# A change to a kernel

A Trainium2 kernel in raw Bass. Each change is traced through the code before it is run; then its result is given, and at the end why.

## The inputs

From the reference program:

~~~python
kernel_name = 'mk_adj_preln_d2_adj_r2_48e021'
~~~

The reference program's inputs, by name, type and shape:

~~~text
x: float32 [16, 512, 384]
adj: bool [16, 512, 512]
L0_gnn_Wq: float32 [384, 384]
L0_gnn_bq: float32 [384]
L0_gnn_Wk: float32 [384, 384]
L0_gnn_bk: float32 [384]
L0_gnn_Wv: float32 [384, 384]
L0_gnn_bv: float32 [384]
L0_gnn_Wf: float32 [384, 384]
L0_gnn_bf: float32 [384]
L1_gnn_W: float32 [12, 384, 32]
L1_gnn_b: float32 [32]
L1_gnn_w_src: float32 [12, 32, 1]
L1_gnn_w_dst: float32 [12, 32, 1]
L1_gnn_H_w: float32 [384, 384]
L1_gnn_H_b: float32 [384]
~~~

## The kernel

This version passes the check below. Parts that the changes do not touch are left out, as marked.

~~~python
from contextlib import ExitStack
import numpy as np
import concourse.bass as bass
from concourse import mybir
F32 = mybir.dt.float32
F32R = mybir.dt.float32r
BF16 = mybir.dt.bfloat16
U8 = mybir.dt.uint8
ALU = mybir.AluOpType
ACT = mybir.ActivationFunctionType
AX_X = mybir.AxisListType.X
START = 1
B, N, D = 16, 512, 384
P = 128
TT = N // P
FC = D // P
NH0, DH0 = 6, 64
NPAIR = NH0 // 2
NH1, DH1 = 12, 32
HG = P // DH1
NG = NH1 // HG
STEPS = NG * TT
EPS = 1e-5
NEG = 9000000000000000.0
SCALE = 1.0 / DH0 ** 0.5
LEAKY = 0.2
# ... lines 27 to 43 stand in the diff
    for _p in range(NPAIR):
        for _i in range(2):
            HOME["turn", _p, _t, _i] = _i
            HOME["s", _p, _t, _i] = 2 + 2 * ((_t + _p // 2) % 2) + _i
AHEAD = {"norm1": 2, "k": 2, "q": 1, "v": 1, "turn": 1, "s": 1}
# ... lines 49 to 52 left out
def both(name, p, t):
    return [(name, p, t, 0), (name, p, t, 1)]
def attention_order():
    order = []
    for p in range(NPAIR):
        for c in range(TT):
            order += both("turn", p, c)
            for tile in S_AFTER.get((p, c), ()):
                order += both("s", *tile)
            order += [("norm1", t) for t in NORM_AFTER.get((p, c), ())]
# ... lines 63 to 65 left out
            order += [("k", KEY_BEHIND[p])]
    return order
# ... lines 68 to 76 stand in the diff
TURN = LAYER2 + attention_order()
def ahead(name):
    return AHEAD.get(name[0], 0)
FIRST = [(0, x) for x in START_UP] + [(ahead(x) - 1, x) for x in attention_order()]
def place(g, *name):
    bank = HOME[name]
    first = [x for x in FIRST if HOME[x[1]] == bank]
    turn = [x for x in TURN if HOME[x] == bank]
    at = g - ahead(name)
# ... lines 86 to 96 left out
def build(nc, x, adj, wq, wk, wv, wf, w1, hw, bc, bf, hb, wsd, ident, pick_in, out):
    with ExitStack() as ctx:
        def sb(name, shape, dt=F32):
            return ctx.enter_context(nc.sbuf_tensor(name, shape, dt))
# ... lines 101 to 106 left out
        ident_f = sb("ident_f", [P, P])
# ... lines 108 to 112 left out
        x_in = sb("x_in", [P, TT, D])
# ... lines 114 to 116 left out
        hn = sb("hn", [P, TT, D])
        mask = sb("mask", [P, TT, N], BF16)
        adjT = sb("adjT", [P, TT, N], BF16)
        hT_hi = [sb("hT1_hi", [P, FC, N], F32R), sb("hT2_hi", [P, FC, N], F32R)]
        hT_lo = [sb("hT1_lo", [P, FC, N], F32R), sb("hT2_lo", [P, FC, N], F32R)]
# ... lines 122 to 132 left out
        v_tok = sb("v_tok", [P, TT, D])
        fin_g = sb("fin_g", [P, D])
        nmax = sb("nmax", [P, NPAIR, TT, 2])
        rsum = sb("rsum", [P, NPAIR, TT, 2])
        rinv = sb("rinv", [P, NPAIR, TT, 2])
        r_rows = sb("r_rows", [P, N], F32R)
        uq_rows = sb("uq_rows", [ROWS, N])
        dstat = sb("dstat", [ROWS, 4])
# ... lines 141 to 147 stand in the diff
            n = int(np.prod(shape))
# ... lines 149 to 155 stand in the diff
        pT_half = [view(4 * k, 2 * TT, 2, DH0) for k in range(2)]
        probs = [view(26 + 8 * i, TT, N) for i in range(4)]
        th = view(0, FC, N)
        numT = view(0, NG, N)
        denT = view(6, N)
        gate = view(8, TT, D)
        h_tok = view(14, TT, D)
        fin_q = view(14, TT, D)
        fin_f = view(20, TT, D)
# ... lines 165 to 170 left out
        feat = view(42, FC, N)
# ... lines 172 to 197 left out
        hi_ready = [sem("hi_ready0"), sem("hi_ready1")]
        xn_ready = sem("xn_ready")
        hn_ready = sem("hn_ready")
# ... lines 201 to 232 left out
        rden_ready = sem("rden_ready")
# ... lines 234 to 244 left out
        def bank_of(g, *name):
            return shared[HOME[name]]
        def mark_full(ins, g, *name):
            ins.then_inc(filled_sem[HOME[name]], 1)
        def mark_drained(ins, g, *name):
            ins.then_inc(drained_sem[HOME[name]], 1)
        def filled(eng, g, *name):
            bank, before = place(g, *name)
            eng.wait_ge(filled_sem[bank], before + 1)
        def drained(eng, g, *name):
            bank, before = place(g, *name)
            eng.wait_ge(drained_sem[bank], START + before + 1)
        def bank_free(eng, g, *name):
            bank, before = place(g, *name)
            eng.wait_ge(drained_sem[bank], START + before)
        def prime(eng, *sems):
            for s in sems:
                eng.sem_inc(s, START)
        def settle(eng):
# ... lines 264 to 269 stand in the diff
            def load_weights(*which):
                for n in which:
                    sp.dma_start(stage[n], w_dram[n].rearrange("(c p) n -> p c n", p=P)).then_inc(weight_in[n], 16)
            def load_x(b):
                sp.dma_start(x_in[:], x[b].rearrange("(t p) d -> p t d", p=P)).then_inc(x_loaded, 16)
# ... lines 275 to 278 left out
            def next_x(b):
                sp.wait_ge(hi_ready[0], (b + 1) * TT)
# ... lines 281 to 320 left out
        def _(pool):
# ... lines 322 to 324 left out
            nc.gpsimd.memset(u_den[:], 0.0).then_inc(pool_setup, 1)
            pool.wait_ge(pool_setup, 3)
            def make_mask(g, t):
# ... lines 328 to 330 left out
                ins = nc.gpsimd.tensor_scalar(mask[:, t], adj_u8[:, t], -NEG, NEG, ALU.mult, ALU.add)
                if t == TT - 1:
                    ins.then_inc(mask_ready, 1)
            def normalise(g, p, t):
                pool.wait_ge(rinv_ready, (g * NPAIR + p) * TT + t + 1)
                settle(pool)
                for i in range(2):
                    pr = probs[p % 2 * 2 + i][:, t]
                    nc.gpsimd.tensor_scalar(pr, pr, rinv[:, p, t, i:i + 1], 1.0,
                                            ALU.mult, ALU.mult).then_inc(probs_ready, 1)
# ... lines 341 to 346 left out
            def norm1(g):
                for t in range(TT):
                    pool.wait_ge(shift_ready[0], g * TT + t + 1)
                    settle(pool)
                    nc.gpsimd.tensor_scalar(x_in[:, t], x_in[:, t], rstd[:, 0, t:t + 1], shift[:, 0, t:t + 1],
                                            ALU.mult, ALU.add).then_inc(xn_ready, 1)
            def make_gate(b, t):
                pool.wait_ge(tanh_ready, b * TT + t + 1)
                settle(pool)
                nc.gpsimd.tensor_scalar(gate[:, t], gate[:, t], 0.5, 0.5, ALU.mult, ALU.add).then_inc(gate_ready, 1)
# ... lines 357 to 363 stand in the diff
            def last_edge(b, n):
                pool.wait_ge(max_ready, b * STEPS + n + 1)
                if n >= 3:
                    pool.wait_ge(agg_done, b * STEPS + n - 2)
                nc.gpsimd.tensor_tensor(edge_at(n, HG - 1), t_ring[:, n % 2], adjT[:, n % TT],
                                        ALU.mult).then_inc(last_edge_ready, 1)
            def add_out(b, t):
# ... lines 371 to 373 left out
                nc.gpsimd.tensor_tensor(fin_g[:], fin_q[:, t], gate[:, t], ALU.mult).then_inc(gated, 1)
# ... lines 375 to 393 left out
            def layer2(b, more, more2):
                root(b, 1)
                pool.wait_ge(hn_ready, (b + 1) * TT)
                for t in range(TT):
                    nc.gpsimd.tensor_tensor(xres[:, t], xres[:, t], hn[:, t], ALU.add).then_inc(resid_ready, 1)
# ... lines 399 to 403 left out
                for t in range(TT):
                    nc.gpsimd.tensor_scalar(hn[:, t], hn[:, t], 1.0, 1.0, ALU.add, ALU.mult).then_inc(h2p_ready, 1)
# ... lines 406 to 440 left out
        def _(act):
            prime(act, num_drained)
            def weight_high(n):
                act.wait_ge(weight_in[n], 16)
                nc.scalar.activation(w_hi[n][:], stage[n], ACT.Copy,
                                     scale=-SCALE if n == "wq" else 1.0).then_inc(split_hi, 1)
            def norm2(b, t):
# ... lines 448 to 459 stand in the diff
                nc.scalar.activation(qk_hi[:, w, p], bank_of(g, name, p)[:], ACT.Identity,
                                     bias=bias_c[:, w * NPAIR + p:w * NPAIR + p + 1]).then_inc(qk_high[name], 1)
            def value(g, t):
                filled(act, g, "v", t)
                mark_drained(nc.scalar.activation(v_tok[:, t], bank_of(g, "v", t)[:, 0:D], ACT.Copy), g, "v", t)
            def exps(g, p, t):
                for i in range(2):
                    n = tile_no(p, t, i)
                    drained(act, g, "s", p, t, i)
# ... lines 469 to 477 left out
            def pT_copy(b, p, c):
                filled(act, b, "turn", p, c, 1)
                mark_drained(nc.scalar.activation(
# ... lines 481 to 486 left out
            def adj_copy(b, c):
                filled(act, b, "adj", c)
                act.wait_ge(edge_ready, START + b * STEPS * (HG - 1))
                act.wait_ge(last_edge_ready, START + b * STEPS)
                mark_drained(nc.scalar.activation(adjT[:, c], bank_of(b, "adj", c)[:, 0:N // 2].bitcast(BF16),
                                                  ACT.Relu, scale=-1.0, bias=1.0), b, "adj", c)
            def elu(b, t):
                act.wait_ge(pos_ready, b * TT + t + 1)
                nc.scalar.activation(fin_f[:, t], fin_f[:, t], ACT.Exp).then_inc(elu_exp, 1)
            def tanh_gate(b, t):
                drained(act, b, "gate", t)
# ... lines 498 to 504 stand in the diff
                nc.scalar.activation(t_ring[:, n % 2], score[HG - 1][:], ACT.Relu, bias=nqT[:, c, h:h + 1]
                                     ).then_inc(relu_ready, 1)
                act.wait_ge(relu_ready, b * STEPS + n + 1)
                nc.scalar.activation(t_ring[:, n % 2], t_ring[:, n % 2], ACT.Identity,
                                     bias=uqT[:, c, DROW + h:DROW + h + 1]).then_inc(max_ready, 1)
            def sums_copy(b, g):
                act.wait_ge(agg_done, b * STEPS + (g + 1) * TT)
                if g == 1:
                    mark_drained(nc.scalar.activation(numT[:, g], bank_of(b, "num", 1)[:], ACT.Copy), b, "num", 1)
                else:
                    nc.scalar.activation(numT[:, g], acc[0][:], ACT.Copy).then_inc(num_drained, 1)
            def attention(g, more, fin):
# ... lines 517 to 520 left out
                exps(g, 1, 3)
                if fin:
# ... lines 523 to 530 stand in the diff
                    elu(g - 1, 1)
                exps(g, 2, 1)
# ... lines 533 to 536 left out
                exps(g, 2, 3)
                if fin:
# ... lines 539 to 546 stand in the diff
                pT_copy(g, 2, 0)
                ctx_high(g, 1)
# ... lines 549 to 558 left out
            def layer2(b, more):
                norm2(b, 0)
                norm2(b, 1)
                adj_copy(b, 0)
                adj_copy(b, 1)
                norm2(b, 2)
# ... lines 565 to 574 stand in the diff
                for c in range(FC):
                    filled(act, b, "feat", c)
                    ps = bank_of(b, "feat", c)
                    nc.scalar.activation(th[:, c], ps[:], ACT.Tanh).then_inc(th_ready, 1)
                    mark_drained(nc.scalar.activation(feat[:, c], ps[:], ACT.Identity,
                                                      bias=bias_c[:, 3 * NPAIR:3 * NPAIR + 1]), b, "feat", c)
                act.wait_ge(logits_b_full, b + 1)
                nc.scalar.activation(rows_b, acc[1][64:64 + ROWS], ACT.Copy).then_inc(logits_b_ready, 1)
# ... lines 583 to 590 stand in the diff
                                     scale=LEAKY - 1.0).then_inc(rows_ready, 1)
                act.wait_ge(logits_used, b + 1)
                nc.scalar.activation(r_full, x_rows, ACT.Exp, scale=1.0 - LEAKY)
                nc.scalar.activation(r_rows[0:NH1], x_rows, ACT.Exp, scale=1.0 - LEAKY).then_inc(rows_ready, 1)
                tanh_gate(b, 0)
# ... lines 596 to 624 stand in the diff
                for name in "kq":
                    qk_hi_copy(0, p, name)
            for t in range(TT):
                value(0, t)
# ... lines 629 to 644 left out
        def _(dve):
            prime(dve, diff_ready, edge_ready, *drained_sem)
            nc.vector.memset(r_rows[:].bitcast(F32), 0.0)
            def weight_low(n):
                i = names.index(n)
                dve.wait_ge(split_hi, i + 1)
                nc.vector.scalar_tensor_tensor(out=w_lo[n][:], in0=stage[n], scalar=-SCALE if n == "wq" else 1.0,
                                               in1=w_hi[n][:].bitcast(F32), op0=ALU.mult,
                                               op1=ALU.subtract).then_inc(split, 1)
            def tile_stats(g, k, t):
                nc.vector.bn_stats(stats[:, k, t], (xres if k else x_in)[:, t]).then_inc(stat_ready[k], 1)
            def mean(g, k, t):
                dve.wait_ge(stat_ready[k], g * TT + t + 1)
                settle(dve)
# ... lines 659 to 663 left out
            def shifts(g, k, t):
                dve.wait_ge(rstd_ready[k], g * TT + t + 1)
# ... lines 666 to 678 stand in the diff
                mark_drained(nc.vector.scalar_tensor_tensor(
                    out=qk_lo[:, w, p], in0=bank_of(g, name, p)[:],
                    scalar=bias_c[:, w * NPAIR + p:w * NPAIR + p + 1], in1=qk_hi[:, w, p].bitcast(F32),
                    op0=ALU.add, op1=ALU.subtract), g, name, p)
            def maxima(g, p, t):
                for i in range(2):
                    n = tile_no(p, t, i)
                    filled(dve, g, "s", p, t, i)
                    if n >= NSM:
                        dve.wait_ge(exp_ready, g * NS + n - NSM + 1)
                    else:
                        dve.wait_ge(exp_ready, g * NS)
                    settle(dve)
                    mark_drained(nc.vector.tensor_tensor_reduce(
                        sm[:, n % NSM], bank_of(g, "s", p, t, i)[:], mask[:, t], 1.0, 3.0e38,
                        ALU.add, ALU.min, nmax[:, p, t, i:i + 1]), g, "s", p, t, i)
            def inverse(g, p, t):
                dve.wait_ge(exp_ready, g * NS + tile_no(p, t, 1) + 1)
                nc.vector.reciprocal(rinv[:, p, t], rsum[:, p, t]).then_inc(rinv_ready, 1)
            def pT_copy(b, p, c):
                filled(dve, b, "turn", p, c, 0)
                mark_drained(nc.vector.tensor_copy(
                    pT_half[c % 2][:, :, 0], bank_of(b, "turn", p, c, 0).rearrange("p (a n) -> p a n", n=DH0)),
                    b, "turn", p, c, 0)
            def ctx_low(b, p):
                dve.wait_ge(ctx_high_ready, b * NPAIR + p + 1)
                nc.vector.scalar_tensor_tensor(out=ctx_lo[:, p], in0=acc[p % 2][:],
                                               scalar=bias_c[:, 2 * NPAIR + p:2 * NPAIR + p + 1],
                                               in1=ctx_hi[:, p].bitcast(F32),
                                               op0=ALU.add, op1=ALU.subtract).then_inc(ctx_ready, 1)
            def residual(b, t):
# ... lines 710 to 712 left out
                mark_drained(nc.vector.tensor_tensor(xres[:, t], bank_of(b, "out", t)[:, 0:D], xb[:, t], ALU.add),
                             b, "out", t)
            def gate_sum(b, t):
# ... lines 716 to 718 left out
                mark_drained(nc.vector.tensor_tensor(gate[:, t], bank_of(b, "gate", t)[:, 0:D], bias_h[:], ALU.add),
                             b, "gate", t)
            def edges(b, n):
                g, c = n // TT, n % TT
                for j in range(HG - 1):
                    if c == 0:
# ... lines 725 to 747 stand in the diff
                dve.wait_ge(elu_exp, b * TT + t + 1)
                nc.vector.scalar_tensor_tensor(out=fin_q[:, t], in0=fin_f[:, t], scalar=1.0,
                                               in1=fin_q[:, t], op0=ALU.min, op1=ALU.add).then_inc(diff_ready, 1)
            def norm1(g):
# ... lines 752 to 755 left out
            def attention(g, more, fin):
# ... lines 757 to 762 left out
                maxima(g, 1, 3)
                if fin:
# ... lines 765 to 768 left out
                inverse(g, 1, 2)
                if fin:
# ... lines 771 to 778 stand in the diff
                    positive(g - 1, 1)
                maxima(g, 2, 1)
                pT_copy(g, 1, 0)
                inverse(g, 2, 0)
                if fin:
                    difference(g - 1, 1)
                maxima(g, 2, 2)
# ... lines 786 to 788 left out
                maxima(g, 2, 3)
                inverse(g, 2, 2)
                if fin:
                    positive(g - 1, 2)
                pT_copy(g, 1, 2)
                inverse(g, 2, 3)
# ... lines 795 to 804 stand in the diff
                if more:
                    qk_low(g + 1, 0, "k")
# ... lines 807 to 817 left out
            def norm2(b, more):
                for t in range(TT):
                    dve.wait_ge(xb_ready, b * TT + t + 1)
                    residual(b, t)
                    drained(dve, b, "out", t)
                    tile_stats(b, 1, t)
                    if t > 0:
                        shifts(b, 1, t - 1)
# ... lines 826 to 835 stand in the diff
            def layer2(b, more, more2):
                if more2:
                    norm1(b + 2)
# ... lines 839 to 841 left out
                settle(dve)
                rows = rows_s
# ... lines 844 to 846 left out
                nc.vector.tensor_reduce(dstat[DROW:ROWS, 0:1], rows[DROW:ROWS], AX_X, ALU.max).then_inc(dstat_step, 1)
                dve.wait_ge(dstat_step, s0 + 2)
                nc.vector.tensor_tensor(dstat[DROW:ROWS, 1:2], dstat[DROW:ROWS, 0:1], dstat[DROW:ROWS, 1:2],
                                        ALU.subtract).then_inc(dstat_step, 1)
                dve.wait_ge(dstat_step, s0 + 3)
                nc.vector.tensor_copy(dstat[0:NH1, 0:2], dstat[DROW:ROWS, 0:2]).then_inc(dstat_step, 1)
                nc.vector.tensor_scalar(dd_rows[DROW:ROWS], rows[DROW:ROWS], dstat[DROW:ROWS, 0:1], None,
                                        ALU.subtract).then_inc(dstat_step, 1)
                dve.wait_ge(dstat_step, s0 + 5)
                nc.vector.tensor_scalar(x_rows, rows[0:NH1], dstat[0:NH1, 0:1], dstat[0:NH1, 1:2],
# ... lines 857 to 859 left out
                filled(dve, b, "uq", 0)
# ... lines 861 to 867 stand in the diff
                                        ALU.subtract).then_inc(rlo_ready, 1)
                gate_sum(b, 2)
                drained(dve, b, "uq", 0)
# ... lines 871 to 876 left out
                if more:
                    dve.wait_ge(mask_ready, b + 2)
# ... lines 879 to 892 stand in the diff
                for t in range(TT):
                    step(0, 0, t)
            dve.wait_ge(consts_in, 16 * NCONST)
            nc.vector.tensor_copy(ident_b[:], ident_f[:])
            nc.vector.tensor_copy(pick[:], pick_stage)
            nc.vector.tensor_scalar(bias_c[:, 0:NPAIR], bias_c[:, 0:NPAIR], -SCALE, None,
                                    ALU.mult).then_inc(consts_ready, 1)
            dve.wait_ge(consts_ready, 1)
# ... lines 901 to 907 stand in the diff
                    qk_low(0, p, name)
            norm1(1)
            dve.wait_ge(mask_ready, 1)
            for t in range(TT):
                maxima(0, 0, t)
                if t > 0:
                    inverse(0, 0, t - 1)
# ... lines 915 to 937 left out
        def _(pe):
            pe.wait_ge(consts_in, 16 * NCONST)
            def three(ps, l_hi, l_lo, r_hi, r_lo):
                for c in range(FC):
                    for i, (l, r) in enumerate(((l_hi, r_hi), (l_hi, r_lo), (l_lo, r_hi))):
                        ins = nc.tensor.matmul(ps, l(c), r(c), start=(c == 0 and i == 0),
                                               stop=(c == FC - 1 and i == 2))
                return ins
            def cols(t, lo):
# ... lines 947 to 960 stand in the diff
                                whole(hT_hi[k]), whole(hT_lo[k])), g, name, c)
            def by_node(g, name, l_hi, l_lo, w, t):
                bank_free(pe, g, name, t)
                mark_full(three(bank_of(g, name, t)[:, 0:D], cols(l_hi, t * P), cols(l_lo, t * P), whole(w_hi[w]),
                                whole(w_lo[w])), g, name, t)
            def hT_ready(g, k):
                for t in range(TT):
                    drained(pe, g, ("norm1", "norm2")[k], t)
            def query_key(g, p, name):
                by_feature(g, name, "w" + name, 0, p)
            def values(g, t):
                by_node(g, "v", hT_hi[0], hT_lo[0], "wv", t)
            def scores(g, p, t):
                if t == 0:
                    drained(pe, g, "q", p)
                    drained(pe, g, "k", p)
                if p == 0 and t < 2 and not (isinstance(g, int) and g == 0):
                    if t == 0:
                        pe.wait_ge(edge_ready, START + g * STEPS * (HG - 1) - 1)
                    else:
                        pe.wait_ge(edge_ready, START + g * STEPS * (HG - 1))
                        pe.wait_ge(relu_ready, g * STEPS)
                for i in range(2):
                    bank_free(pe, g, "s", p, t, i)
                q = slice(t * P, (t + 1) * P)
                terms = ((qk_hi, qk_hi), (qk_lo, qk_hi), (qk_hi, qk_lo))
                for n, (l, r) in enumerate(terms):
                    for i in range(2):
                        rows = slice(i * DH0, (i + 1) * DH0)
                        ins = nc.tensor.matmul(bank_of(g, "s", p, t, i)[:], l[rows, 0, p, q], r[rows, 1, p],
                                               start=(n == 0), stop=(n == len(terms) - 1))
                        if n == len(terms) - 1:
                            mark_full(ins, g, "s", p, t, i)
            def turn_probs(b, p, c):
# ... lines 995 to 999 left out
                for i in range(2):
                    for t in range(TT):
                        for half in range(2):
                            rows = slice(half * DH0, (half + 1) * DH0)
                            at = (i * TT + t) * DH0
                            ins = nc.tensor.transpose(bank_of(b, "turn", p, c, half)[:, at:at + DH0],
# ... lines 1006 to 1009 left out
            def context(b, p, c):
# ... lines 1011 to 1014 left out
                for i in range(2):
                    drained(pe, b, "turn", p, c, i)
                for i in range(2):
                    f = (2 * p + i) * DH0
                    ins = nc.tensor.matmul(acc[p % 2][i * DH0:(i + 1) * DH0], v_tok[:, c, f:f + DH0],
                                           pT[c % 2][:, i], start=(c == 0), stop=(c == TT - 1))
                if c == TT - 1:
                    ins.then_inc(ctx_full, 1)
            def turn_adj(b, c):
                bank_free(pe, b, "adj", c)
                for t in range(TT):
                    ins = nc.tensor.transpose(bank_of(b, "adj", c)[:, t * P // 2:(t + 1) * P // 2].bitcast(BF16),
                                              mask[:, t, c * P:(c + 1) * P], ident_b[:])
                mark_full(ins, b, "adj", c)
            def gate_product(b, t):
                by_node(b, "gate", hT_hi[1], hT_lo[1], "hw", t)
            def logits(b, c):
                pe.wait_ge(th_ready, b * FC + c + 1)
                if c == 0:
                    pe.wait_ge(ctx_ready, b * NPAIR + 2)
                lo = 64 * (c % 2)
                ins = nc.tensor.matmul(acc[1][lo:lo + ROWS], wsd_f[:, c], th[:, c], start=(c < 2), stop=(c > 0),
# ... lines 1037 to 1048 stand in the diff
                        pe.wait_ge(edge_ready, START + b * STEPS * (HG - 1) + (g * TT - 1) * (HG - 1) + j + 1)
                    else:
# ... lines 1051 to 1057 stand in the diff
                g, c = n // TT, n % TT
                pe.wait_ge(edge_ready, START + b * STEPS * (HG - 1) + (n + 1) * (HG - 1))
# ... lines 1060 to 1064 left out
                num = bank_of(b, "num", 1) if g == 1 else acc[0]
                if c == 0 and g == 1:
                    bank_free(pe, b, "num", 1)
# ... lines 1068 to 1074 stand in the diff
                if g == 1 and c == TT - 1:
                    mark_full(ins, b, "num", 1)
                for j in range(HG):
                    ins = nc.tensor.matmul(acc[1][j * DH1:j * DH1 + NG], u_den[:, c, g, j],
# ... lines 1079 to 1094 stand in the diff
                        turn_probs(g, p, c)
                        for tile in S_AFTER.get((p, c), ()):
# ... lines 1097 to 1103 stand in the diff
                            context(g, p, c - 1)
                    context(g, p, TT - 1)
# ... lines 1106 to 1109 left out
            def layer2(b, more):
                pe.wait_ge(ctx_ready, (b + 1) * NPAIR)
                for t in range(TT):
# ... lines 1113 to 1124 stand in the diff
                for c in range(FC):
                    by_feature(b, "feat", "w1", 1, c)
                for c in range(FC):
# ... lines 1128 to 1135 stand in the diff
                bank_free(pe, b, "uq", 0)
                settle(pe)
                for c in range(TT):
                    ins = nc.tensor.transpose(bank_of(b, "uq", 0)[:, c * ROWS:(c + 1) * ROWS],
                                              uq_rows[:, c * P:(c + 1) * P], ident_f[0:ROWS, 0:ROWS])
                mark_full(ins, b, "uq", 0)
                gate_product(b, 2)
                pe.wait_ge(rlo_ready, b + 1)
# ... lines 1144 to 1149 stand in the diff
                    aggregate(b, n)
# ... lines 1151 to 1178 stand in the diff
                for name in "kq":
                    query_key(0, p, name)
            pe.wait_ge(split, 3)
            for t in range(TT):
                values(0, t)
            for t in range(TT):
                scores(0, 0, t)
# ... lines 1186 to 1231 left out
~~~

## The check

Each version is built for the chip and then run in the instruction-level simulator with its race detector on. The run must end, and the outputs must be finite and agree with the reference within bounds. A version can fail by a data race, a semaphore race, a deadlock, NaN or inf, wrong values, a read of memory that it has not written, or a refusal by the build. The simulator fills memory that was never written with NaN and refuses most reads of bytes that still belong to an earlier tile.

## Change 1, to the kernel above

~~~diff
--- before.py
+++ after.py
@@ -27,17 +27,20 @@
 DROW = 32
 ROWS = DROW + NH1
 NSM = 4
+TANH_AT = {2: 1, 3: 2, 6: 3}
 SPREADS = (3, 0, 1, 2)
+def head_of(g, j):
+    return j // 2 * 2 * NG + 2 * g + j % 2
 HOME = {
     ("k", 0): 2, ("k", 1): 3, ("k", 2): 5, ("q", 0): 1, ("q", 1): 4, ("q", 2): 1,
-    ("v", 0): 1, ("v", 1): 1, ("v", 2): 1, ("v", 3): 0,
+    ("v", 0): 0, ("v", 1): 1, ("v", 2): 0, ("v", 3): 1,
     ("out", 0): 3, ("out", 1): 4, ("out", 2): 5, ("out", 3): 0,
     ("adj", 0): 1, ("adj", 1): 2, ("adj", 2): 3, ("adj", 3): 4,
     ("norm2", 0): 5, ("norm2", 1): 0, ("norm2", 2): 2, ("norm2", 3): 3,
     ("feat", 0): 5, ("feat", 1): 0, ("feat", 2): 2,
     ("gate", 0): 0, ("gate", 1): 1, ("gate", 2): 0, ("gate", 3): 1,
     ("tok", 0): 3, ("tok", 1): 4, ("tok", 2): 5, ("tok", 3): 2, ("uq", 0): 5,
-    ("num", 1): 0, ("fin", 0): 0, ("fin", 1): 0, ("fin", 2): 1, ("fin", 3): 1,
+    ("num", 1): 0, ("fin", 0): 0, ("fin", 1): 1, ("fin", 2): 0, ("fin", 3): 1,
     ("norm1", 0): 2, ("norm1", 1): 3, ("norm1", 2): 4, ("norm1", 3): 5,
 }
 for _t in range(TT):
@@ -68,9 +71,9 @@
 LAYER2 = ([("out", t) for t in range(TT)] + [("adj", c) for c in range(TT)]
           + [("norm2", 0), ("norm2", 1), ("q", 0), ("norm2", 2), ("norm2", 3), ("q", 1),
              ("feat", 0), ("feat", 1), ("feat", 2), ("tok", 0), ("tok", 1), ("tok", 2), ("tok", 3),
-             ("gate", 0), ("gate", 1), ("uq", 0), ("gate", 2), ("gate", 3), ("q", 2), ("num", 1), ("v", 0)]
-          + both("s", 0, 0) + both("s", 0, 1) + [("v", 1), ("fin", 0)] + both("s", 0, 2) + [("v", 2), ("fin", 1)]
-          + both("s", 0, 3) + [("fin", 2), ("v", 3), ("fin", 3)] + both("s", 1, 0))
+             ("gate", 0), ("gate", 1), ("uq", 0), ("gate", 2), ("gate", 3), ("v", 0), ("q", 2), ("num", 1), ("v", 1)]
+          + both("s", 0, 0) + both("s", 0, 1) + [("fin", 0), ("fin", 1)] + both("s", 0, 2) + [("v", 2)]
+          + both("s", 0, 3) + [("v", 3), ("fin", 2), ("fin", 3)] + both("s", 1, 0))
 START_UP = ([("norm1", t) for t in range(TT)]
             + [("k", 0), ("q", 0), ("k", 1), ("q", 1), ("k", 2), ("q", 2), ("v", 0), ("v", 1), ("v", 2), ("v", 3)]
             + [x for t in range(TT) for x in both("s", 0, t)] + both("s", 1, 0))
@@ -141,7 +144,7 @@
         uqT = sb("uqT", [P, TT, ROWS])
         nqT = sb("nqT", [P, TT, NH1])
         u_den = sb("u_den", [P, TT, NG, HG, NG])
-        rden = sb("rden", [P, TT, NG, HG])
+        rden = sb("rden", [P, TT, NH1])
         KB = 256
         arena = sb("arena", [P, 58 * KB])
         def view(start_kb, *shape):
@@ -149,7 +152,7 @@
             v = arena[:, int(start_kb * KB):int(start_kb * KB) + n]
             if len(shape) == 1:
                 return v
-            names_ = "abc"[:len(shape)]
+            names_ = "abcd"[:len(shape)]
             return v.rearrange("p (%s) -> p %s" % (" ".join(names_), " ".join(names_)),
                                **{c: s for c, s in zip(names_, shape)})
         pT = [view(4 * k, 2, N) for k in range(2)]
@@ -264,6 +267,12 @@
             eng.sem_inc(waits_passed[eng.engine], 1)
         def tile_no(p, t, i):
             return (p * TT + t) * 2 + i
+        def halves(tensor, m):
+            pair, half = m // 2, m % 2
+            return tensor[:, :, pair * 2 * P:(pair + 1) * 2 * P].rearrange(
+                "p c (t h n) -> p t c h n", t=2, h=2)[:, :, :, half]
+        def turned(bank_, blocks):
+            return bank_[:, 0:2 * blocks * DH0].rearrange("p (t c n) -> p t c n", t=2, c=blocks)
         block = ctx.enter_context(nc.Block())
         @block.sync
         def _(sp):
@@ -357,7 +366,8 @@
             def times_u(b, c):
                 if c == 0:
                     drained(pool, b, "uq", 0)
-                drained(pool, b, "tok", c)
+                drained(pool, b, "tok", c // 2 * 2)
+                drained(pool, b, "tok", c // 2 * 2 + 1)
                 h = h_tok[:, c].rearrange("p (a e) -> p a e", a=NH1)
                 nc.gpsimd.tensor_tensor(h, h, uqT[:, c, 0:NH1].unsqueeze(2).to_broadcast([P, NH1, DH1]),
                                         ALU.mult).then_inc(hu_ready, 1)
@@ -448,12 +458,15 @@
                 act.wait_ge(shift_ready[1], b * TT + t + 1)
                 nc.scalar.activation(hn[:, t], xres[:, t], ACT.Relu,
                                      bias=shift[:, 1, t:t + 1], scale=rstd[:, 1, t:t + 1]).then_inc(hn_ready, 1)
-            def turned_high(g, k, t):
-                name = ("norm1", "norm2")[k]
-                filled(act, g, name, t)
-                nc.scalar.activation(hT_hi[k][:, :, t * P:(t + 1) * P],
-                                     bank_of(g, name, t)[:, 0:D].rearrange("p (c n) -> p c n", c=FC),
-                                     ACT.Relu).then_inc(hi_ready[k], 1)
+            def turned_high1(g, t):
+                filled(act, g, "norm1", t)
+                nc.scalar.activation(hT_hi[0][:, :, t * P:(t + 1) * P],
+                                     bank_of(g, "norm1", t)[:, 0:D].rearrange("p (c n) -> p c n", c=FC),
+                                     ACT.Relu).then_inc(hi_ready[0], 1)
+            def turned_high2(b, m):
+                filled(act, b, "norm2", m)
+                nc.scalar.activation(halves(hT_hi[1], m), turned(bank_of(b, "norm2", m), FC),
+                                     ACT.Copy).then_inc(hi_ready[1], 1)
             def qk_hi_copy(g, p, name):
                 w = "qk".index(name)
                 filled(act, g, name, p)
@@ -498,7 +511,7 @@
                 nc.scalar.activation(gate[:, t], gate[:, t], ACT.Tanh, scale=0.5).then_inc(tanh_ready, 1)
             def last_maxima(b, n):
                 g, c = n // TT, n % TT
-                h = g * HG + HG - 1
+                h = head_of(g, HG - 1)
                 if c == 0:
                     act.wait_ge(r_spread, b * NH1 + g * HG + SPREADS.index(HG - 1) + 1)
                 act.wait_ge(last_edge_ready, START + b * STEPS + max(n - 1, 0))
@@ -523,8 +536,8 @@
                     elu(g - 1, 0)
                 pT_copy(g, 0, 2)
                 if more:
-                    turned_high(g + 1, 0, 0)
-                    turned_high(g + 1, 0, 1)
+                    turned_high1(g + 1, 0)
+                    turned_high1(g + 1, 1)
                 pT_copy(g, 0, 3)
                 exps(g, 2, 0)
                 if fin:
@@ -539,8 +552,8 @@
                     elu(g - 1, 2)
                 pT_copy(g, 1, 2)
                 if more:
-                    turned_high(g + 1, 0, 2)
-                    turned_high(g + 1, 0, 3)
+                    turned_high1(g + 1, 2)
+                    turned_high1(g + 1, 3)
                 pT_copy(g, 1, 3)
                 if fin:
                     elu(g - 1, 3)
@@ -565,10 +578,10 @@
                 adj_copy(b, 2)
                 norm2(b, 3)
                 adj_copy(b, 3)
-                turned_high(b, 1, 0)
-                turned_high(b, 1, 1)
-                turned_high(b, 1, 2)
-                turned_high(b, 1, 3)
+                turned_high2(b, 0)
+                turned_high2(b, 1)
+                turned_high2(b, 2)
+                turned_high2(b, 3)
                 if more:
                     qk_hi_copy(b + 1, 0, "q")
                     qk_hi_copy(b + 1, 1, "q")
@@ -583,8 +596,9 @@
                 act.wait_ge(gated, START + b * TT)
                 for t in range(TT):
                     filled(act, b, "tok", t)
-                    mark_drained(nc.scalar.activation(h_tok[:, t], bank_of(b, "tok", t)[:, 0:D], ACT.Copy),
-                                 b, "tok", t)
+                    mark_drained(nc.scalar.activation(
+                        h_tok[:, t // 2 * 2:t // 2 * 2 + 2].rearrange("p t (c h n) -> p t c h n", c=FC, h=2)[:, :, :, t % 2],
+                        turned(bank_of(b, "tok", t), FC), ACT.Copy), b, "tok", t)
                 act.wait_ge(dstat_step, b * 5 + 5)
                 nc.scalar.activation(uq_rows[0:NH1], dd_rows[DROW:ROWS], ACT.Exp)
                 nc.scalar.activation(uq_rows[DROW:ROWS], dd_rows[DROW:ROWS], ACT.Exp,
@@ -596,29 +610,30 @@
                 drained(act, b, "uq", 0)
                 for n in range(STEPS):
                     last_maxima(b, n)
-                    if n < 3:
-                        tanh_gate(b, n + 1)
+                    if more and n == 1:
+                        value(b + 1, 0)
+                    if n in TANH_AT:
+                        tanh_gate(b, TANH_AT[n])
                     if more and n == 4:
                         qk_hi_copy(b + 1, 2, "q")
                     if n % TT == 1 and n > 1:
                         sums_copy(b, n // TT - 1)
                     if more and n == 8:
-                        value(b + 1, 0)
+                        value(b + 1, 1)
                 if more:
                     exps(b + 1, 0, 0)
                 sums_copy(b, NG - 1)
                 if more:
-                    value(b + 1, 1)
                     exps(b + 1, 0, 1)
                     value(b + 1, 2)
                     exps(b + 1, 0, 2)
+                    value(b + 1, 3)
                     exps(b + 1, 0, 3)
-                    value(b + 1, 3)
                     exps(b + 1, 1, 0)
             weight_high("wk")
             weight_high("wq")
             for t in range(TT):
-                turned_high(0, 0, t)
+                turned_high1(0, t)
             weight_high("wv")
             act.wait_ge(consts_ready, 1)
             for p in range(NPAIR):
@@ -666,13 +681,17 @@
                 nc.vector.scalar_tensor_tensor(out=shift[:, k, t:t + 1], in0=mv[:, k, t, 0:1], scalar=-1.0,
                                                in1=rstd[:, k, t:t + 1], op0=ALU.mult, op1=ALU.mult
                                                ).then_inc(shift_ready[k], 1)
-            def turned_low(g, k, t):
-                name = ("norm1", "norm2")[k]
-                dve.wait_ge(hi_ready[k], g * TT + t + 1)
-                s = slice(t * P, (t + 1) * P)
+            def turned_low1(g, t):
+                dve.wait_ge(hi_ready[0], g * TT + t + 1)
+                tile = slice(t * P, (t + 1) * P)
                 mark_drained(nc.vector.scalar_tensor_tensor(
-                    out=hT_lo[k][:, :, s], in0=bank_of(g, name, t)[:, 0:D].rearrange("p (c n) -> p c n", c=FC),
-                    scalar=0.0, in1=hT_hi[k][:, :, s].bitcast(F32), op0=ALU.max, op1=ALU.subtract), g, name, t)
+                    out=hT_lo[0][:, :, tile], in0=bank_of(g, "norm1", t)[:, 0:D].rearrange("p (c n) -> p c n", c=FC),
+                    scalar=0.0, in1=hT_hi[0][:, :, tile].bitcast(F32), op0=ALU.max, op1=ALU.subtract), g, "norm1", t)
+            def turned_low2(b, m):
+                dve.wait_ge(hi_ready[1], b * TT + m + 1)
+                mark_drained(nc.vector.tensor_tensor(
+                    halves(hT_lo[1], m), turned(bank_of(b, "norm2", m), FC), halves(hT_hi[1], m).bitcast(F32),
+                    ALU.subtract), b, "norm2", m)
             def qk_low(g, p, name):
                 w = "qk".index(name)
                 dve.wait_ge(qk_high[name], g * NPAIR + p + 1)
@@ -725,23 +744,26 @@
                         dve.wait_ge(r_spread, b * NH1 + g * HG + SPREADS.index(j) + 1)
                     if j == 0 and n >= 3:
                         dve.wait_ge(agg_done, b * STEPS + n - 2)
-                    q = DROW + g * HG + j
+                    q = DROW + head_of(g, j)
                     nc.vector.scalar_tensor_tensor(out=edge_at(n, j), in0=score[j][:],
                                                    scalar=uqT[:, c, q:q + 1], in1=adjT[:, c],
                                                    op0=ALU.max, op1=ALU.mult).then_inc(edge_ready, 1)
-            def inverse_den(b, t):
-                filled(dve, b, "fin", t)
-                nc.vector.reciprocal(rden[:, t], bank_of(b, "fin", t)[:, D:N].rearrange("p (j s) -> p s j", j=HG)
-                                     [:, 0:NG]).then_inc(rden_ready, 1)
-            def divide(b, t):
-                dve.wait_ge(rden_ready, b * TT + t + 1)
+            def inverse_den(b, m):
+                tiles, heads = slice(m // 2 * 2, m // 2 * 2 + 2), slice(m % 2 * 2 * NG, (m % 2 + 1) * 2 * NG)
+                filled(dve, b, "fin", m)
+                sums = turned(bank_of(b, "fin", m), NG + 1)[:, :, NG].rearrange("p t (j s) -> p t s j", j=2)
+                nc.vector.reciprocal(rden[:, tiles, heads].rearrange("p t (g j) -> p t g j", g=NG),
+                                     sums[:, :, 0:NG]).then_inc(rden_ready, 1)
+            def divide(b, m):
+                dve.wait_ge(rden_ready, b * TT + m + 1)
+                tiles, heads = slice(m // 2 * 2, m // 2 * 2 + 2), slice(m % 2 * 2 * NG, (m % 2 + 1) * 2 * NG)
                 mark_drained(nc.vector.tensor_tensor(
-                    fin_f[:, t].rearrange("p (a e) -> p a e", a=NH1),
-                    bank_of(b, "fin", t)[:, 0:D].rearrange("p (a e) -> p a e", a=NH1),
-                    rden[:, t].rearrange("p g j -> p (g j)").unsqueeze(2).to_broadcast([P, NH1, DH1]),
-                    ALU.mult), b, "fin", t)
+                    fin_f[:, tiles].rearrange("p t (a e) -> p t a e", e=DH1)[:, :, heads],
+                    bank_of(b, "fin", m).rearrange("p (t a e) -> p t a e", t=2, e=DH1)[:, :, 0:2 * NG],
+                    rden[:, tiles, heads].unsqueeze(3).to_broadcast([P, 2, 2 * NG, DH1]), ALU.mult), b, "fin", m)
             def positive(b, t):
-                drained(dve, b, "fin", t)
+                drained(dve, b, "fin", t // 2 * 2)
+                drained(dve, b, "fin", t // 2 * 2 + 1)
                 nc.vector.scalar_tensor_tensor(out=fin_q[:, t], in0=fin_f[:, t], scalar=0.0, in1=hn[:, t],
                                                op0=ALU.max, op1=ALU.subtract).then_inc(pos_ready, 1)
             def difference(b, t):
@@ -771,8 +793,8 @@
                     difference(g - 1, 0)
                 inverse(g, 1, 3)
                 if more:
-                    turned_low(g + 1, 0, 0)
-                    turned_low(g + 1, 0, 1)
+                    turned_low1(g + 1, 0)
+                    turned_low1(g + 1, 1)
                 pT_copy(g, 0, 3)
                 maxima(g, 2, 0)
                 if fin:
@@ -795,10 +817,10 @@
                 if fin:
                     difference(g - 1, 2)
                 if more:
-                    turned_low(g + 1, 0, 2)
+                    turned_low1(g + 1, 2)
                 pT_copy(g, 1, 3)
                 if more:
-                    turned_low(g + 1, 0, 3)
+                    turned_low1(g + 1, 3)
                 if fin:
                     positive(g - 1, 3)
                 pT_copy(g, 2, 0)
@@ -826,10 +848,10 @@
                     mean(b, 1, t)
                     variance(b, 1, t)
                 shifts(b, 1, TT - 1)
-                turned_low(b, 1, 0)
-                turned_low(b, 1, 1)
-                turned_low(b, 1, 2)
-                turned_low(b, 1, 3)
+                turned_low2(b, 0)
+                turned_low2(b, 1)
+                turned_low2(b, 2)
+                turned_low2(b, 3)
                 if more:
                     qk_low(b + 1, 0, "q")
                     qk_low(b + 1, 1, "q")
@@ -861,7 +883,9 @@
                 uq_ps = bank_of(b, "uq", 0)[:, 0:TT * ROWS].rearrange("p (c r) -> p c r", c=TT)
                 nc.vector.tensor_scalar(nqT[:], uq_ps[:, :, DROW:ROWS], -1.0, None, ALU.mult)
                 for g in range(NG):
-                    nc.vector.tensor_copy(u_den[:, :, g, :, g], uq_ps[:, :, g * HG:(g + 1) * HG])
+                    nc.vector.tensor_copy(
+                        u_den[:, :, g, :, g].rearrange("p c (h j) -> p c h j", h=2),
+                        uq_ps[:, :, 0:NH1].rearrange("p c (h g j) -> p c h g j", h=2, g=NG)[:, :, :, g])
                 mark_drained(nc.vector.tensor_copy(uqT[:], uq_ps), b, "uq", 0)
                 dve.wait_ge(rows_ready, 2 * b + 2)
                 nc.vector.tensor_tensor(r_rows[DROW:ROWS], r_full, r_rows[0:NH1].bitcast(F32),
@@ -879,14 +903,22 @@
                     maxima(b + 1, 0, 0)
                 dve.wait_ge(agg_done, (b + 1) * STEPS)
                 nc.vector.tensor_copy(denT, acc[1][:]).then_inc(den_drained, 1)
-                for t in range(TT):
-                    if more and t < TT - 1:
-                        maxima(b + 1, 0, t + 1)
-                    if more:
-                        inverse(b + 1, 0, t)
-                    inverse_den(b, t)
-                    divide(b, t)
-                if more:
+                if more:
+                    maxima(b + 1, 0, 1)
+                    inverse(b + 1, 0, 0)
+                for m in range(2):
+                    inverse_den(b, m)
+                    divide(b, m)
+                if more:
+                    maxima(b + 1, 0, 2)
+                    inverse(b + 1, 0, 1)
+                    maxima(b + 1, 0, 3)
+                    inverse(b + 1, 0, 2)
+                for m in range(2, 4):
+                    inverse_den(b, m)
+                    divide(b, m)
+                if more:
+                    inverse(b + 1, 0, 3)
                     maxima(b + 1, 1, 0)
             dve.wait_ge(x_loaded, 16)
             for step in (tile_stats, mean, variance, shifts):
@@ -901,7 +933,7 @@
             weight_low("wk")
             weight_low("wq")
             for t in range(TT):
-                turned_low(0, 0, t)
+                turned_low1(0, t)
             weight_low("wv")
             for p in range(NPAIR):
                 for name in "kq":
@@ -947,14 +979,30 @@
                 return lambda c: t[:, c, lo:lo + P]
             def whole(t):
                 return lambda c: t[:, c, :]
-            def turn_norm(g, k, t):
-                name = ("norm1", "norm2")[k]
-                bank_free(pe, g, name, t)
-                pe.wait_ge((xn_ready, hn_ready)[k], g * TT + t + 1)
+            def turn_halves(banks, blocks, source):
+                for t in range(2):
+                    for c in range(blocks):
+                        for half in range(2):
+                            rows = slice(half * DH0, (half + 1) * DH0)
+                            at = (t * blocks + c) * DH0
+                            ins = nc.tensor.transpose(banks[half][0][:, at:at + DH0], source(t, c)[rows],
+                                                      ident_f[rows, rows])
+                            if (t, c) == (1, blocks - 1):
+                                mark_full(ins, *banks[half][1])
+            def turn_norm1(g, t):
+                bank_free(pe, g, "norm1", t)
+                pe.wait_ge(xn_ready, g * TT + t + 1)
                 for c in range(FC):
-                    ins = nc.tensor.transpose(bank_of(g, name, t)[:, c * P:(c + 1) * P],
-                                              (x_in, hn)[k][:, t, c * P:(c + 1) * P], ident_f[:])
-                mark_full(ins, g, name, t)
+                    ins = nc.tensor.transpose(bank_of(g, "norm1", t)[:, c * P:(c + 1) * P],
+                                              x_in[:, t, c * P:(c + 1) * P], ident_f[:])
+                mark_full(ins, g, "norm1", t)
+            def turn_norm2(b, pair):
+                for half in range(2):
+                    bank_free(pe, b, "norm2", 2 * pair + half)
+                pe.wait_ge(hn_ready, b * TT + 2 * pair + 2)
+                settle(pe)
+                turn_halves([(bank_of(b, "norm2", 2 * pair + half), (b, "norm2", 2 * pair + half)) for half in range(2)],
+                            FC, lambda t, c: hn[:, 2 * pair + t, c * P:(c + 1) * P])
             def by_feature(g, name, w, k, c):
                 bank_free(pe, g, name, c)
                 mark_full(three(bank_of(g, name, c)[:], cols(w_hi[w], c * P), cols(w_lo[w], c * P),
@@ -1037,12 +1085,12 @@
                                        skip_group_check=True)
                 if c > 0:
                     ins.then_inc((logits_b_full, logits_full)[c - 1], 1)
-            def turn_feat(b, t):
-                bank_free(pe, b, "tok", t)
-                for c in range(FC):
-                    ins = nc.tensor.transpose(bank_of(b, "tok", t)[:, c * P:(c + 1) * P],
-                                              feat[:, c, t * P:(t + 1) * P], ident_f[:])
-                mark_full(ins, b, "tok", t)
+            def turn_feat(b, pair):
+                for half in range(2):
+                    bank_free(pe, b, "tok", 2 * pair + half)
+                settle(pe)
+                turn_halves([(bank_of(b, "tok", 2 * pair + half), (b, "tok", 2 * pair + half)) for half in range(2)], FC,
+                            lambda t, c: feat[:, c, (2 * pair + t) * P:(2 * pair + t + 1) * P])
             def spread(b, g, j):
                 if g > 0:
                     if j < HG - 1:
@@ -1051,7 +1099,7 @@
                         pe.wait_ge(relu_ready, b * STEPS + g * TT)
                 else:
                     drained(pe, b, *(("tok", 3), ("tok", 0), ("tok", 1), ("uq", 0))[j])
-                h = g * HG + j
+                h = head_of(g, j)
                 nc.tensor.matmul(score[j][:], pick[:, h:h + 1].to_broadcast([P, P]), r_rows[:], start=True,
                                  stop=True).then_inc(r_spread, 1)
             def aggregate(b, n):
@@ -1068,7 +1116,7 @@
                 if c == 0 and g == 2:
                     pe.wait_ge(num_drained, START + b * 2 + 1)
                 for j in range(HG):
-                    f = (g * HG + j) * DH1
+                    f = head_of(g, j) * DH1
                     ins = nc.tensor.matmul(num[j * DH1:(j + 1) * DH1], h_tok[:, c, f:f + DH1],
                                            edge_at(n, j), start=(c == 0), stop=(c == TT - 1),
                                            skip_group_check=True)
@@ -1079,16 +1127,16 @@
                                            edge_at(n, j), start=(n == 0),
                                            stop=(n == STEPS - 1), skip_group_check=True)
                 ins.then_inc(agg_done, 1)
-            def turn_sums(b, t):
-                if t == 0:
+            def turn_sums(b, pair):
+                if pair == 0:
                     pe.wait_ge(num_drained, START + (b + 1) * 2)
                     drained(pe, b, "num", 1)
                     pe.wait_ge(den_drained, b + 1)
-                bank_free(pe, b, "fin", t)
-                ps = bank_of(b, "fin", t)
-                for g in range(NG):
-                    nc.tensor.transpose(ps[:, g * P:(g + 1) * P], numT[:, g, t * P:(t + 1) * P], ident_f[:])
-                mark_full(nc.tensor.transpose(ps[:, D:N], denT[:, t * P:(t + 1) * P], ident_f[:]), b, "fin", t)
+                for half in range(2):
+                    bank_free(pe, b, "fin", 2 * pair + half)
+                settle(pe)
+                turn_halves([(bank_of(b, "fin", 2 * pair + half), (b, "fin", 2 * pair + half)) for half in range(2)], NG + 1,
+                            lambda t, c: (numT[:, c] if c < NG else denT)[:, (2 * pair + t) * P:(2 * pair + t + 1) * P])
             def attention(g, more):
                 for p in range(NPAIR):
                     for c in range(TT):
@@ -1097,7 +1145,7 @@
                             scores(g, *tile)
                         if more:
                             for t in NORM_AFTER.get((p, c), ()):
-                                turn_norm(g + 1, 0, t)
+                                turn_norm1(g + 1, t)
                             if (p, c) in KEY_AFTER:
                                 query_key(g + 1, KEY_AFTER[p, c], "k")
                         if c > 0:
@@ -1113,12 +1161,10 @@
                     by_node(b, "out", ctx_hi, ctx_lo, "wf", t)
                 for c in range(TT):
                     turn_adj(b, c)
-                turn_norm(b, 1, 0)
-                turn_norm(b, 1, 1)
+                turn_norm2(b, 0)
                 if more:
                     query_key(b + 1, 0, "q")
-                turn_norm(b, 1, 2)
-                turn_norm(b, 1, 3)
+                turn_norm2(b, 1)
                 if more:
                     query_key(b + 1, 1, "q")
                 hT_ready(b, 1)
@@ -1128,8 +1174,8 @@
                     logits(b, c)
                 for c in range(FC):
                     drained(pe, b, "feat", c)
-                for t in range(TT):
-                    turn_feat(b, t)
+                for pair in range(2):
+                    turn_feat(b, pair)
                 gate_product(b, 0)
                 gate_product(b, 1)
                 pe.wait_ge(rows_ready, 2 * b + 1)
@@ -1144,6 +1190,8 @@
                 for j in SPREADS:
                     spread(b, 0, j)
                 gate_product(b, 3)
+                if more:
+                    values(b + 1, 0)
                 for n in range(STEPS):
                     if more and n == STEPS - 1:
                         scores(b + 1, 0, 0)
@@ -1151,28 +1199,23 @@
                     if more and n == 1:
                         query_key(b + 1, 2, "q")
                     if more and n == 5:
-                        values(b + 1, 0)
+                        values(b + 1, 1)
                     if n in (1, 5):
                         for j in SPREADS:
                             spread(b, n // TT + 1, j)
                 if more:
                     scores(b + 1, 0, 1)
-                    values(b + 1, 1)
                 turn_sums(b, 0)
                 if more:
                     scores(b + 1, 0, 2)
                     values(b + 1, 2)
+                    scores(b + 1, 0, 3)
+                    values(b + 1, 3)
                 turn_sums(b, 1)
-                if more:
-                    scores(b + 1, 0, 3)
-                turn_sums(b, 2)
-                if more:
-                    values(b + 1, 3)
-                turn_sums(b, 3)
                 if more:
                     scores(b + 1, 1, 0)
             for t in range(TT):
-                turn_norm(0, 0, t)
+                turn_norm1(0, t)
             hT_ready(0, 0)
             pe.wait_ge(split, 2)
             for p in range(NPAIR):
~~~

### Trace

1. The diff, hunk by hunk.
- Constants: `TANH_AT`, `head_of`. HOME moves v to banks 0,1,0,1 and fin to 0,1,0,1.
- `LAYER2`: v0 goes before q2, v1 after num; fin0/fin1 and fin2/fin3 become pairs.
- `rden` is [P,TT,NH1]; `view` gets a fourth letter.
- New helpers `halves` and `turned`.
- Pool `times_u` waits for both tok banks of a pair.
- ACT: `turned_high1`/`turned_high2`, `last_maxima` head, tok copy, places of tanh and value.
- DVE: `turned_low1`/`turned_low2`, `edges` head, `inverse_den`, `divide`, `positive`, the u_den copy, the tail order.
- PE: `turn_halves`, `turn_norm1`/`turn_norm2`, `turn_feat`, `turn_sums`, heads in `spread` and `aggregate`, places of values, scores and sums.

2. Bank turns. Does PE visit each bank in the listed order? Bank 0 is listed gate2, v0, num1, fin0, v2, fin2. PE issues `gate_product(b, 2)`, then gate 3 and `values(b + 1, 0)`, the num group at n=4..7, `turn_sums(b, 0)`, `values(b + 1, 2)`, `turn_sums(b, 1)`: the same. Bank 1 is listed gate3, q2, v1, fin1, v3, fin3. PE: gate 3, q2 at n=1, v1 at n=5, fin1, v3, fin3: the same. Bank 5 has out2, norm2 0, feat0, tok2, uq, and bank 2 has adj1, norm2 2, feat2, tok3: both match. At start-up bank 1 has q0, q2, v1, v3 and bank 0 has v0, v2, as issued. How `place` counts the last batch stands in lines left out; entries skipped in that batch already preceded fin2 on bank 1 in the old table, so that need is not new.

3. `turn_halves`. Each source slice is [64,128] at partition 0 or 64, identity `ident_f[rows, rows]` starts at the same partition, and the output is [128,64]. With blocks=3, `at` runs 0,64,...,320; with blocks=4 it ends at 448+64=512, exactly one bank. Do two row tiles write one bank? The Trainium skill's PSUM page warns that different row tiles may not share a bank at once. Half 0 always writes `banks[0]` and half 1 `banks[1]`: 5/0, 2/3, 3/4, 5/2, 0/1 are all different pairs. `mark_full` rides on each half's last transpose at (1, blocks-1), and the tensor-engine page says matmuls complete in program order. Closed.

4. norm2 data. `halves` maps bank (t,c,n) to hT[c, pair*256+t*128+half*64+n]. Source partition half*64+n is that token of tile 2*pair+t. For m=3: pair 1, half 1, t=1 gives tokens 448..511, correct. Dropping Relu is harmless, because `hn` was already written with `ACT.Relu`; the low part is ps minus hi. The operands are [P,2,3,64] on both sides. `hi_ready[1]` still rises four times per batch. `turn_norm2` waits for `b*TT + 2*pair + 2`, so both source tiles are written.

5. Deadlock in the norm2 stage? Pair 1 needs hn 3. ACT does adj_copy(2) before norm2(3), and PE has issued all `turn_adj` calls first. Banks 2 and 3 need adj1 and adj2 drained, both before ACT's wait for norm2's transposes. Closed. Pool later rewrites `hn` by adding 1 behind waits in lines left out. PE finishes all hn transposes no later than the fill of ("norm2",3), but the wait itself is not visible.

6. tok. Bank (t,c,n) holds feature c*128+half*64+n of token tile 2*pair+t. ACT's target is `"p t (c h n) -> p t c h n"` indexed by t % 2, for tiles t//2*2 and the next: the same mapping. A full tile now needs both banks, and `times_u` waits for both. `spread` waits for tok3, tok0, tok1 and uq, whose banks 2,3,4,5 are unchanged.

7. Head order. `head_of(0,·)` = 0,1,6,7; `head_of(1,·)` = 2,3,8,9; `head_of(2,·)` = 4,5,10,11: each head once. `spread`, `edges`, `last_maxima` and `aggregate` all use it. u_den splits slot as (h j) and the source as (h g j), giving head 6h+2g+j, equal to head_of(g,2h+j). No consumer keeps g*HG+j.

8. Sums back. numT[:, g] partition j*32+e belongs to head_of(g,j). Half 0 carries j=0,1, so bank column c*64+j*32+e is head 2g+j; half 1 is head 6+2g+j. `divide` views a=8 blocks of 32 per t, takes six, and writes `heads` 0..5 or 6..11. Block c=3 is denT: partition j*32+g gives column 192+j*32+g. `turned(...)[:, :, NG]` as (j s), permuted to s j and cut to 3, yields g,j, and rden is viewed (g j). They match. `divide` has one PSUM input and P plus three dims per operand. `positive` waits for both halves. Counts `b*TT+m+1` hold with four inverses.

9. Early v0. PE needs gate2 drained; DVE's `gate_sum(b, 2)` precedes its later uq drain step and does not need v0. ACT copies v0 after `last_maxima(b, 1)`, which needs only edge progress. num1 at n=4 waits for that drain. The ring lets Pool and DVE reach n=3 after agg 0, and PE's agg 0..3 do not need bank 0. ACT n=1 needs nothing from agg 4. No cycle. v_tok[0] of the old batch was last read by `context`, earlier on PE than the v0 fill.

10. v1 at PE n=5 needs q2 drained; ACT's q2 high copy is at n=4 and v1 is copied at n=8. The old v0 had the same dependence. fin1 then needs v1 drained, which ACT does before the last sums copy.

11. Tail, in order. DVE: maxima 0,1; inverse 0; den/divide 0,1; maxima 2; inverse 1; maxima 3; inverse 2; den/divide 2,3; inverse 3; maxima(1,0). PE: scores 1, sums 0, scores 2, v2, scores 3, v3, sums 1, scores(1,0). ACT: exps 0, sums copy 2, exps 1, v2, exps 2, v3, exps 3, exps(1,0).
- v2/v3 need fin0/fin1 drained: `divide` 0,1 needs only sums 0.
- maxima 3 has n=6,7 and waits for exp 3,4 = exps 1; closed.
- inverse 2 waits for exp 6 = exps 2, which needs maxima 2.
- sums 1 needs v2, v3 drained; ACT's v3 follows exps 2; closed.
- inverse 3 needs exps 3, which needs maxima 3. No loop.

12. `TANH_AT`. ACT now gives tanh 1,2,3 at n=2,3,6. Can Pool's `make_gate(b,3)` block `last_edge(4)`, which ACT needs at n=6 (`last_edge_ready` 5 above the batch base)? That would hang if Pool calls it before last_edge(4). Pool's calls are in lines left out and the diff does not change them. No printed line shows such a cycle; this remains the open risk.

13. Arena. numT 0..6 and denT 6..8 KiB are read by `turn_sums(b, 1)` before next-attention turns. PE completion order and the turn fills order pT copies behind it. fin_f is written only after `agg_done` of the whole batch. `settle(pe)` only increments a private count.

14. Weighing: bank order, head mapping and layouts all close. The riskiest new accesses are the row-tiled transposes, closed by separate banks per half, and `fin` division, closed by the `heads` mapping. The residual doubt is Pool's gate calls and the hn rewrite behind hidden waits. The forecast is a pass, with deadlock as the main alternative.

Verdict before the run: it passes the check (chance of passing: 80 in 100).

### Result

The version passed the check. It also gave the right result on a Trainium2 chip.

## Why change 1 passed

A near version failed with a data race:

~~~text
PsumBankConflict: PSUM bank conflict (core 0): PE WRITE(work0) and the earlier DVE READ(work0) both use PSUM bank 0, partitions 0-31, and nothing orders them: the earlier instruction is DVE instruction #241 and engine PE is only synchronized with DVE instructions through #235.
Prior Instruction I-2355 : DVE Reciprocal out=[dt.float32@rden_set:[[48, 128], [12, 2], [1, 6]]] in=[dt.float32@work0_set+192:[[512, 128], [256, 2], [1, 3], [32, 2]]]  update:S[rden_ready]++1
[cut]
~~~

From that version to this one:

~~~diff
--- before.py
+++ after.py
@@ -751,4 +751,5 @@
             def inverse_den(b, m):
                 tiles, heads = slice(m // 2 * 2, m // 2 * 2 + 2), slice(m % 2 * 2 * NG, (m % 2 + 1) * 2 * NG)
+                filled(dve, b, "fin", m)
                 sums = turned(bank_of(b, "fin", m), NG + 1)[:, :, NG].rearrange("p t (j s) -> p t s j", j=2)
                 nc.vector.reciprocal(rden[:, tiles, heads].rearrange("p t (g j) -> p t g j", g=NG),
~~~

The result holds because each reader of the re-laid sums still starts behind PE's transposes. Bank 0 passes from the drained "num" group to "fin" 0. `bank_free(pe, b, "fin", 2 * pair + half)` covers the bank's previous drain, which ACT marks in `sums_copy`. It says nothing of a DVE read made ahead of the fill.

In `inverse_den`, `filled(dve, b, "fin", m)` holds the reciprocal until `mark_full` on that half's last transpose. `divide` has no fill wait of its own. It waits for `rden_ready`, so the same line protects it too, and its `mark_drained` then frees the bank after both reads.

The near version lacks exactly that line. Its message names the Reciprocal I-2355 reading `work0_set+192` with steps 256, 1 and 32: the denominators of block 3. The output `rden_set` has no offset, so this is m = 0. PE's write to bank 0 is synchronized with DVE only through #235, while the read is #241. The deciding rule, that PE and DVE may not touch one bank and quadrant unordered, comes from the message and from the Trainium skill's PSUM page. Wrong or stale sums there are likely, but no such value was shown.

The layout also had to agree: `head_of`, the `u_den` copy and the `heads` slices use one numbering, and the outputs matched.

The trace in hindsight. The forecast was right. Steps 7, 8 and 11 carried most of it: head numbering, the block at column 192 (the message's `+192` agrees) and the tail order. Step 8 checked the layout and the `rden_ready` counts but did not quote `filled(dve, b, "fin", m)`, the one wait that orders both DVE reads behind PE, so the riskiest access was closed incompletely. Steps 2, 5 and 12 left something to hidden lines: `place`, Pool's rewrite of `hn`, and Pool's `make_gate` calls. The pass settles that none of these deadlocked or raced in the checked run; the chip run adds a right result there.

To carry over. When PSUM transposes are regrouped so that one bank feeds a reciprocal and then a multiply, check that the first reader waits for that bank's fill and that the second is chained to the first. A bank-free wait on the writer, counted from another engine's drain, does not order an early read.
